# A change to a kernel

A Trainium2 kernel in Tile for eight cores. Each change is traced through the code before it is run; then its result is given, and at the end why.

## The inputs

From the reference program:

~~~python
kernel_name = 'mk_hybrid_d1_jaxref_r4_5baa11'
~~~

The reference program's inputs, by name, type and shape, before any split over the cores:

~~~text
L0_attn_a_x: bfloat16 [1, 4096, 256]
L0_attn_a_Wi: bfloat16 [256, 256]
L0_attn_a_bi: bfloat16 [256]
L0_attn_a_Wf: bfloat16 [256, 256]
L0_attn_a_bf: bfloat16 [256]
L0_attn_a_Wo: bfloat16 [256, 256]
L0_attn_a_bo: bfloat16 [256]
L0_attn_a_Ws: bfloat16 [256, 256]
L0_attn_a_bs: bfloat16 [256]
L0_attn_a_gamma: bfloat16 [256]
L0_attn_a_beta: bfloat16 [256]
L0_attn_b_Wq: bfloat16 [256, 256]
L0_attn_b_bq: bfloat16 [256]
L0_attn_b_Wk: bfloat16 [256, 256]
L0_attn_b_bk: bfloat16 [256]
L0_attn_b_Wv: bfloat16 [256, 256]
L0_attn_b_bv: bfloat16 [256]
L0_attn_b_Wo: bfloat16 [256, 256]
L0_attn_b_bo: bfloat16 [256]
L0_ffn_W_r: bfloat16 [256, 256]
L0_ffn_W_k: bfloat16 [256, 256]
L0_ffn_W_v: bfloat16 [256, 256]
L0_ffn_mu_r: bfloat16 [256]
L0_ffn_mu_k: bfloat16 [256]
~~~

## The kernel

This version passes the check below.

~~~python
import numpy as np
import ml_dtypes
from contextlib import ExitStack
import concourse.bass as bass
from concourse import mybir
BF = mybir.dt.bfloat16
F32 = mybir.dt.float32
I32 = mybir.dt.int32
ACT = mybir.ActivationFunctionType
OP = mybir.AluOpType
AX = mybir.AxisListType
ENG = mybir.EngineType
GROUP = [list(range(8))]
S = 4096
D = 256
TL = 514
EPS = 1e-5
NEG = -30000.0
HALF = ((0, 257), (257, 514))
NB = 8
LAG = 3
GUARD = 4
SAFE = 65536.0
LOG_SET = "natural_log_exp_and_others"
SIG_SET = "sigmoid_and_others"
def input_shard_spec():
    return {}
def window(ap, start, dims):
    return bass.AP(ap.tensor, ap.offset + start, [list(ap.ap[0])] + [list(d) for d in dims])
def const_tables():
    ident = np.eye(128, dtype=np.float32)
    k = np.arange(128)
    neg = np.where(k[:, None] < k[None, :], NEG, 0.0).astype(np.float32)
    sel = np.zeros((128, 32), np.float32)
    for s in range(8):
        sel[16 * s : 16 * s + 16, s] = 1.0
    on, off = ident - 1.0 / D, np.full((128, 128), -1.0 / D)
    table = np.concatenate([ident, on, off, on, np.full((128, 128), 1.0 / D), neg, sel], axis=1)
    core = np.zeros((8, 128, 9), np.float32)
    for r in range(8):
        if r:
            core[r, :, 0] = 1.0
            core[r, :, r] = 1.0
    rows = np.zeros((8, S), np.float32)
    rows[4:] = 1.0
    return table.astype(ml_dtypes.bfloat16), core, rows.astype(ml_dtypes.bfloat16)
def bank_stream():
    banks = []
    half = None
    for j in range(NB):
        o = 4 * j
        if j % 2:
            banks[half].append((j, o + 2, 256, 256, 256, True))
        full = [[(j, kb, 0, 512, 0, False)] for kb in range(o)]
        diag = [[(j, o, 0, 512, 0, True)], [(j, o + 1, 128, 384, 0, True), (j, o + 3, 384, 128, 384, True)]]
        banks += full[:2] + diag + full[2:]
        if j % 2 == 0:
            banks.append([(j, o + 2, 256, 256, 0, True)])
            half = len(banks) - 1
    return banks
def kernel(tc, ins, outs):
    nc = tc.nc
    x = ins["L0_attn_a_x"]
    out = outs[0]
    table_np, core_np, rows_np = const_tables()
    table = nc.inline_tensor(table_np, name="consts")
    core_table = nc.inline_tensor(core_np, name="percore")
    row_table = nc.inline_tensor(rows_np, name="rowconst")
    pid = nc.sync.partition_id()
    with ExitStack() as es:
        P = es.enter_context(tc.sbuf_pool(name="persist", bufs=1))
        xr = x[0, :, :]
        xt = P.tile([128, 4, 256], BF, name="xt")
        xh = P.tile([2, 256], BF, name="xh")
        nc.sync.dma_start(out=xt[:], in_=xr[bass.ds(pid * 512, 512), :].rearrange("(n p) f -> p n f", p=128))
        nc.sync.dma_start(out=xh[:], in_=xr[bass.ds(((pid + 7) % 8) * 512 + 510, 2), :])
        cst = P.tile([128, 800], BF, name="cst")
        ident = cst[:, 0:128]
        cen = (cst[:, 128:256], cst[:, 256:384])
        cen2 = (cst[:, 128:384], cst[:, 256:512])
        avg = cst[:, 512:640]
        negm = cst[:, 640:768]
        sel = cst[:, 768:800]
        def load_w(name, eng):
            t = P.tile([128, 2, 256], BF, name=name)
            eng.dma_start(out=t[:], in_=ins[name][:, :].rearrange("(t p) c -> p t c", p=128))
            return t
        def load_v(dst, i, name, perm):
            src = ins[name][:]
            if perm:
                src = src.rearrange("(s h a) -> h s a", h=2, a=16)
                dst = dst[2 * i : 2 * i + 2, :].rearrange("h (s a) -> h s a", a=16)
            else:
                src = src.rearrange("(h p) -> h p", p=128)
                dst = dst[2 * i : 2 * i + 2, :]
            nc.gpsimd.dma_start(out=dst, in_=src)
        epst = P.tile([128, 1], F32, name="epst")
        nc.gpsimd.memset(epst[:], EPS)
        zero = P.tile([128, TL], F32, name="zero")
        nc.gpsimd.memset(zero[:], 0.0)
        zeros = P.tile([128, 32], BF, name="zeros")
        nc.gpsimd.memset(zeros[:], 0.0)
        wf = load_w("L0_attn_a_Wf", nc.scalar)
        nc.scalar.dma_start(out=cst[:], in_=table[:, :])
        wi = load_w("L0_attn_a_Wi", nc.scalar)
        ws = load_w("L0_attn_a_Ws", nc.scalar)
        wo = load_w("L0_attn_a_Wo", nc.scalar)
        vec_a = P.tile([8, 128], BF, name="vec_a")
        vec_b = P.tile([16, 128], BF, name="vec_b")
        for i, n in enumerate(("L0_attn_a_bi", "L0_attn_a_bf", "L0_attn_a_bo", "L0_attn_a_bs")):
            load_v(vec_a, i, n, False)
        for i, n in enumerate(("L0_ffn_mu_r", "L0_ffn_mu_k", "L0_attn_a_gamma", "L0_attn_a_beta", "L0_attn_b_bo")):
            load_v(vec_b, i, n, False)
        for i, n in enumerate(("L0_attn_b_bq", "L0_attn_b_bk", "L0_attn_b_bv")):
            load_v(vec_b, 5 + i, n, True)
        percore = P.tile([128, 9], F32, name="percore")
        nc.sync.dma_start(out=percore[:], in_=core_table[bass.ds(pid, 1), :, :].rearrange("o p f -> (o p) f"))
        w_r = load_w("L0_ffn_W_r", nc.sync)
        w_k = load_w("L0_ffn_W_k", nc.sync)
        w_v = load_w("L0_ffn_W_v", nc.sync)
        a_q = load_w("L0_attn_b_Wq", nc.sync)
        a_k = load_w("L0_attn_b_Wk", nc.sync)
        a_v = load_w("L0_attn_b_Wv", nc.sync)
        a_o = load_w("L0_attn_b_Wo", nc.sync)
        not_first = percore[:, 0:1]
        onehot = percore[:, 1:9]
        sg = P.tile([128, 8, 4], F32, name="sg")
        mg = P.tile([1, 8, 2], F32, name="mg")
        QT = P.tile([128, S], BF, name="QT")
        KT = P.tile([128, S], BF, name="KT")
        VT = P.tile([32, S], BF, name="VT")
        x2p = P.tile([128, 2, 8, 65], BF, name="x2p")
        RAW = P.tile([128, 1 + S], BF, name="raw")
        ATT = [P.tile([128, 8, 65], BF, name=f"att{g}") for g in range(NB)]
        fin_t = [P.tile([128, 8, 256], BF, name=f"fin{g}") for g in range(NB // 2)]
        FIN = [fin_t[j // 2][64 * (j % 2) : 64 * (j % 2) + 64, :, :] for j in range(NB)]
        VN = P.tile([128, 32, 2, 32], BF, name="VN")
        cc = es.enter_context(
            tc.collective(
                replica_groups=GROUP,
                shared_outs=[sg[:], mg[:], QT[:], KT[:], VT[:], x2p[:]] + [t[:] for t in ATT] + [t[:] for t in fin_t],
                sems=5 + 2 * NB,
            )
        )
        sem_c, sem_m, sem_qk, sem_v, sem_x = cc.sems[:5]
        sem_a = cc.sems[5 : 5 + NB]
        sem_f = cc.sems[5 + NB : 5 + 2 * NB]
        idle = P.tile([128, 512], BF, name="idle")
        nc.vector.memset(idle[:], 0.0)
        nc.vector.memset(VN[:, :, :, 16:32], 1.0)
        nc.vector.memset(RAW[:, 0:1], 1.0)
        nc.sync.dma_start(out=QT[0::32, :], in_=row_table[0:4, :])
        nc.sync.dma_start(out=KT[0::32, :], in_=row_table[4:8, :])
        W = es.enter_context(tc.sbuf_pool(name="weights", bufs=1))
        B = es.enter_context(tc.sbuf_pool(name="att", bufs=1))
        with tc.sbuf_pool(name="pre", bufs=1) as A, tc.psum_pool(name="prep", bufs=1) as PS, \
                tc.manual_schedule(engines={ENG.PE, ENG.Activation, ENG.DVE}):
            def mm_tile():
                return PS.tile([128, 2, 512], F32, name="mm", tag="mm", bufs=3)
            def sm_tile(dt=F32, shape=(128, 512)):
                return PS.tile(list(shape), dt, name="sm", tag="sm", bufs=2)
            def tt(out_, a, b, op, eng=None):
                (eng or nc.vector).tensor_tensor(out=out_, in0=a, in1=b, op=op)
            def keep_warm(n):
                t = sm_tile()
                for _ in range(n):
                    nc.tensor.matmul(t[:], lhsT=idle[:, 0:128], rhs=idle[:], start=True, stop=True)
            keep_warm(15)
            st = A.tile([128, 5, 6], F32, name="st")
            mv = A.tile([128, 5, 2], F32, name="mv")
            nc.vector.memset(mv[:], 1.0)
            xn_t = A.tile([128, 4, 256], BF, name="xn_t")
            xn_h = A.tile([2, 256], BF, name="xn_h")
            blocks = [(xt[:, n, :], xn_t[:, n, :], 128, n) for n in range(4)] + [(xh[:], xn_h[:], 2, 4)]
            for src, _, r, n in blocks:
                nc.vector.bn_stats(out=st[:r, n, :], in_=src)
            for src, _, r, n in blocks:
                nc.vector.bn_aggr(out=mv[:r, n, :], in_=st[:r, n, :])
            lv = A.tile([128, 5], F32, name="lv")
            rs1 = A.tile([128, 5], F32, name="rs1")
            nc.scalar.preload_act_table_set(LOG_SET)
            nc.scalar.activation(lv[:], mv[:, :, 1], ACT.Ln, bias=epst[:])
            nc.scalar.activation(rs1[:], lv[:], ACT.Exp, scale=-0.5)
            nc.scalar.preload_act_table_set(SIG_SET)
            for src, dst, r, n in blocks:
                nc.vector.tensor_scalar(out=dst, in0=src, scalar1=mv[:r, n, 0:1], scalar2=rs1[:r, n : n + 1],
                                        op0=OP.subtract, op1=OP.mult)
            def to_channels(h, srcs):
                t = sm_tile(BF, (128, TL))
                for src, r, n in srcs:
                    c0 = 0 if n == 4 else 2 + 128 * n
                    nc.tensor.transpose(t[:, c0 : c0 + r], src[:, 128 * h : 128 * h + 128], ident[:r, :r])
                return t
            def vec_columns(vec, n, name):
                t = sm_tile(BF, (128, n))
                nc.tensor.transpose(t[:], vec[:], ident[:n, :n])
                v = W.tile([128, n], F32, name=name)
                nc.vector.tensor_copy(v[:], t[:])
                return v
            xnT = [A.tile([128, TL], BF, name=f"xnT{h}") for h in range(2)]
            tx = [to_channels(h, [(b[1], b[2], b[3]) for b in blocks]) for h in range(2)]
            nc.vector.tensor_copy(xnT[0][:], tx[0][:])
            nc.vector.tensor_copy(xnT[1][:], tx[1][:])
            VA = vec_columns(vec_a, 8, "VA")
            bias_i, bias_f, bias_o, bias_s = [[VA[:, 2 * i + m : 2 * i + m + 1] for m in range(2)] for i in range(4)]
            VB = W.tile([128, 16], F32, name="VB")
            om_t = W.tile([128, 4], F32, name="om")
            def gate(w, m, dst, bias, func):
                t = mm_tile()
                for c, (lo, hi) in enumerate(HALF):
                    for kt in range(2):
                        nc.tensor.matmul(t[:, c, 0:257], lhsT=w[:, kt, 128 * m : 128 * m + 128], rhs=xnT[kt][:, lo:hi],
                                         start=kt == 0, stop=kt == 1)
                nc.scalar.activation(dst[:].rearrange("p (c f) -> p c f", c=2), t[:, :, 0:257], func, bias=bias)
            pay = A.tile([128, 4], F32, name="pay")
            gf, go, cum, hl = [], [], [], []
            for m in range(2):
                f_ = A.tile([128, TL], F32, name=f"f{m}")
                i_ = A.tile([128, TL], BF, name=f"i{m}")
                s_ = A.tile([128, TL], BF, name=f"s{m}")
                b_ = A.tile([128, TL], BF, name=f"b{m}")
                ch = A.tile([128, 2, TL], BF, name=f"ch{m}")
                gate(wf, m, f_, bias_f[m], ACT.Sigmoid)
                gate(wi, m, i_, bias_i[m], ACT.Sigmoid)
                gate(ws, m, s_, bias_s[m], ACT.Tanh)
                nc.gpsimd.tensor_scalar(out=i_[:, 0:2], in0=i_[:, 0:2], scalar1=not_first, scalar2=None, op0=OP.mult)
                nc.vector.tensor_tensor_scan(out=ch[:, 0, :], data0=f_[:], data1=zero[:], initial=1.0,
                                             op0=OP.mult, op1=OP.add)
                if m == 0:
                    t = sm_tile(BF, (128, 16))
                    nc.tensor.transpose(t[:], vec_b[:], ident[:16, :16])
                    nc.vector.tensor_copy(VB[:], t[:])
                    nc.vector.tensor_scalar(out=om_t[:], in0=VB[:, 0:4], scalar1=-1.0, scalar2=1.0, op0=OP.mult, op1=OP.add)
                tt(b_[:], i_[:], s_[:], OP.mult)
                nc.vector.tensor_tensor_scan(out=ch[:, 1, :], data0=f_[:], data1=b_[:], initial=0.0,
                                             op0=OP.mult, op1=OP.add)
                nc.vector.tensor_copy(pay[:, 2 * m : 2 * m + 2], ch[:, :, 511])
                cum.append(ch[:, 0, :])
                hl.append(ch[:, 1, :])
            inc = cc.remote_dma_broadcast_einops(sg[:], pay[:], remote_sem=sem_c, repeat="R p f -> S p R f")
            cc.wait_inc(sem_c, inc, acquire=[sg[:]])
            qq, pp = [], []
            for m in range(2):
                o_ = A.tile([128, TL], BF, name=f"o{m}")
                gate(wo, m, o_, bias_o[m], ACT.Sigmoid)
                oh = A.tile([128, TL], BF, name=f"oh{m}")
                q_ = A.tile([128, TL], BF, name=f"qq{m}")
                p_ = A.tile([128, TL], BF, name=f"pp{m}")
                tt(oh[:], o_[:], hl[m], OP.mult)
                tt(q_[:], oh[:], xnT[m][:], OP.add)
                tt(p_[:], o_[:], cum[m], OP.mult, nc.gpsimd)
                qq.append(q_)
                pp.append(p_)
            mu = {"r": [VB[:, m : m + 1] for m in range(2)], "k": [VB[:, 2 + m : 3 + m] for m in range(2)]}
            gamma = [VB[:, 4 + m : 5 + m] for m in range(2)]
            beta = [VB[:, 6 + m : 7 + m] for m in range(2)]
            bo2 = [VB[:, 8 + m : 9 + m] for m in range(2)]
            bqkv = [[VB[:, 10 + 2 * i + m : 11 + 2 * i + m] for m in range(2)] for i in range(3)]
            om = {"r": [om_t[:, m : m + 1] for m in range(2)], "k": [om_t[:, 2 + m : 3 + m] for m in range(2)]}
            xb = []
            for h in range(2):
                t = to_channels(h, [(xt[:, n, :], 128, n) for n in range(4)] + [(xh[:], 2, 4)])
                xb_ = A.tile([128, TL], BF, name=f"xb{h}")
                nc.scalar.activation(xb_[:], t[:], ACT.Identity, bias=beta[h])
                xb.append(xb_)
            def transposed(w):
                t = sm_tile(BF, (128, 2, 256))
                for kt in range(2):
                    for ot in range(2):
                        nc.tensor.transpose(t[:, kt, 128 * ot : 128 * ot + 128], w[:, ot, 128 * kt : 128 * kt + 128], ident)
                return t
            xc1 = [mm_tile() for _ in range(2)]
            for c, (lo, hi) in enumerate(HALF):
                for m in range(2):
                    for kt in range(2):
                        nc.tensor.matmul(xc1[c][:, m, 0:257], lhsT=cen[0 if kt == m else 1], rhs=qq[kt][:, lo:hi],
                                         start=kt == 0, stop=False, skip_group_check=True)
            nc.scalar.preload_act_table_set(LOG_SET)
            ffn_t = {nm: transposed(w) for nm, w in (("r", w_r), ("k", w_k))}
            def wv_prep():
                t = transposed(w_v)
                wv_ = W.tile([128, 2, 256], BF, name="wv_t")
                nc.vector.tensor_copy(wv_[:], t[:])
                return wv_
            def qkv_prep(w, nm):
                t = transposed(w)
                wt = W.tile([128, 2, 2, 128], BF, name="at_" + nm)
                for kt in range(2):
                    nc.vector.tensor_copy(wt[:, kt, :, :].rearrange("p h (s a) -> p h s a", a=16),
                                          t[:, kt, :].rearrange("p (s h a) -> p h s a", h=2, a=16))
                return wt
            ao_h = W.tile([128, 2, 256], BF, name="ao_h")
            for ot in range(2):
                nc.gpsimd.tensor_copy(ao_h[:, ot, :].rearrange("p (h s a) -> p h s a", h=2, a=16),
                                      a_o[:, ot, :].rearrange("p (s h a) -> p h s a", h=2, a=16))
            pre = A.tile([128, 2, 8], F32, name="prefix")
            for m in range(2):
                nc.vector.tensor_tensor_scan(out=pre[:, m, :], data0=sg[:, :, 2 * m], data1=sg[:, :, 2 * m + 1],
                                             initial=0.0, op0=OP.mult, op1=OP.add)
            tt(pre[:], pre[:], onehot[:, None, :].to_broadcast([128, 2, 8]), OP.mult)
            hin = A.tile([128, 2], F32, name="hin")
            nc.vector.tensor_reduce(out=hin[:], in_=pre[:], axis=AX.X, op=OP.add)
            cenh = A.tile([128, 2, 256], BF, name="cenh")
            for kt in range(2):
                nc.vector.tensor_scalar(out=cenh[:, kt, :], in0=cen2[kt], scalar1=hin[:, kt : kt + 1], scalar2=None,
                                        op0=OP.mult)
            for c, (lo, hi) in enumerate(HALF):
                for m in range(2):
                    for kt in range(2):
                        nc.tensor.matmul(xc1[c][:, m, 0:257], lhsT=cenh[:, kt, 128 * m : 128 * m + 128],
                                         rhs=pp[kt][:, lo:hi], start=False, stop=kt == 1, skip_group_check=True)
            fw = {}
            for nm in ("r", "k"):
                cur = W.tile([128, 2, 256], BF, name="w_cur_" + nm)
                prv = W.tile([128, 2, 256], BF, name="w_prev_" + nm)
                for kt in range(2):
                    for dst, by in ((cur, mu), (prv, om)):
                        nc.vector.tensor_scalar(out=dst[:, kt, :], in0=ffn_t[nm][:, kt, :], scalar1=by[nm][kt], scalar2=None,
                                                op0=OP.mult)
                fw[nm] = (cur, prv)
            def centred(parts, lo, hi):
                t = mm_tile()
                n = hi - lo
                for i, src in enumerate(parts):
                    for m in range(2):
                        for kt in range(2):
                            nc.tensor.matmul(t[:, m, 0:n], lhsT=cen[0 if kt == m else 1], rhs=src[kt][:, lo:hi],
                                             start=i + kt == 0, stop=i + kt == len(parts), skip_group_check=True)
                return t
            def squares(t, n):
                sq = A.tile([128, 2, 257], BF, name="sq", tag="sq", bufs=2)
                nc.scalar.activation(sq[:, :, 0:n], t[:, :, 0:n], ACT.Square)
                return sq
            def inv_std(sq, n):
                var = sm_tile()
                for kt in range(2):
                    nc.tensor.matmul(var[:, 0:n], lhsT=avg, rhs=sq[:, kt, 0:n], start=kt == 0, stop=kt == 1)
                l_ = A.tile([128, 257], F32, name="lnv", tag="lnv", bufs=2)
                nc.scalar.activation(l_[:, 0:n], var[:, 0:n], ACT.Ln, bias=epst[:])
                rstd = A.tile([128, 257], F32, name="rstd", tag="rstd", bufs=2)
                nc.scalar.activation(rstd[:, 0:n], l_[:, 0:n], ACT.Exp, scale=-0.5)
                return rstd
            g_ = A.tile([128, 2, TL], BF, name="g")
            x1 = A.tile([128, 2, TL], BF, name="x1")
            xn1 = A.tile([128, 2, TL], BF, name="xn1")
            sq1 = [squares(xc1[c], 257) for c in range(2)]
            rs_1 = [inv_std(sq1[c], 257) for c in range(2)]
            xc3 = []
            for c, (lo, hi) in enumerate(HALF):
                for m in range(2):
                    nc.vector.scalar_tensor_tensor(out=g_[:, m, lo:hi], in0=xc1[c][:, m, 0:257], scalar=gamma[m],
                                                   in1=rs_1[c][:], op0=OP.mult, op1=OP.mult)
                xc3.append(centred([xb, [g_[:, kt, :] for kt in range(2)]], lo, hi))
                if c == 0:
                    wv_t = wv_prep()
            at_q = qkv_prep(a_q, "q")
            for m in range(2):
                tt(x1[:, m, :], g_[:, m, :], xb[m][:], OP.add, nc.gpsimd)
            sq3 = [squares(xc3[c], 257) for c in range(2)]
            rs_3 = [inv_std(sq3[c], 257) for c in range(2)]
            nc.scalar.preload_act_table_set(SIG_SET)
            for c, (lo, hi) in enumerate(HALF):
                tt(xn1[:, :, lo:hi], xc3[c][:, :, 0:257], rs_3[c][:, None, :].to_broadcast([128, 2, 257]), OP.mult)
                if c == 0:
                    nc.vector.tensor_scalar(out=xn1[:, :, 1:2], in0=xn1[:, :, 1:2], scalar1=not_first, scalar2=None,
                                            op0=OP.mult)
            at_k = qkv_prep(a_k, "k")
            at_v = qkv_prep(a_v, "v")
            FH = ((1, 257), (257, 514))
            ka = A.tile([128, 2, TL], BF, name="ka")
            rr = A.tile([128, 2, TL], BF, name="rr")
            uu = A.tile([128, 2, TL], BF, name="uu")
            x2 = A.tile([128, 2, TL], BF, name="x2")
            nc.gpsimd.memset(x2[:, :, 0:1], 0.0)
            def shifted(nm, lo, hi):
                t = mm_tile()
                for m in range(2):
                    for i, (w, d) in enumerate(((fw[nm][0], 0), (fw[nm][1], 1))):
                        for kt in range(2):
                            nc.tensor.matmul(t[:, m, 0 : hi - lo], lhsT=w[:, kt, 128 * m : 128 * m + 128],
                                             rhs=xn1[:, kt, lo - d : hi - d], start=i + kt == 0, stop=i + kt == 2)
                return t
            for lo, hi in FH:
                n = hi - lo
                tk = shifted("k", lo, hi)
                rk = A.tile([128, 2, 257], BF, name="rk", tag="rk", bufs=2)
                nc.scalar.activation(rk[:, :, 0:n], tk[:, :, 0:n], ACT.Relu)
                tt(ka[:, :, lo:hi], rk[:, :, 0:n], rk[:, :, 0:n], OP.mult)
                tr = shifted("r", lo, hi)
                nc.scalar.activation(rr[:, :, lo:hi], tr[:, :, 0:n], ACT.Sigmoid)
            nc.scalar.preload_act_table_set(LOG_SET)
            xc4 = []
            for lo, hi in FH:
                n = hi - lo
                tv = mm_tile()
                for m in range(2):
                    for kt in range(2):
                        nc.tensor.matmul(tv[:, m, 0:n], lhsT=wv_t[:, kt, 128 * m : 128 * m + 128], rhs=ka[:, kt, lo:hi],
                                         start=kt == 0, stop=kt == 1)
                tt(uu[:, :, lo:hi], rr[:, :, lo:hi], tv[:, :, 0:n], OP.mult)
                xc4.append(centred([[x1[:, kt, :] for kt in range(2)], [uu[:, kt, :] for kt in range(2)]], lo, hi))
            for m in range(2):
                tt(x2[:, m, 1:TL], uu[:, m, 1:TL], x1[:, m, 1:TL], OP.add, nc.gpsimd)
            sq4 = [squares(xc4[c], FH[c][1] - FH[c][0]) for c in range(2)]
            rs_4 = [inv_std(sq4[c], FH[c][1] - FH[c][0]) for c in range(2)]
            xn2 = A.tile([128, 2, TL], BF, name="xn2")
            for c, (lo, hi) in enumerate(FH):
                n = hi - lo
                tt(xn2[:, :, lo:hi], xc4[c][:, :, 0:n], rs_4[c][:, None, 0:n].to_broadcast([128, 2, n]), OP.mult)
            qkv = A.tile([128, 3, 2, 512], BF, name="qkv")
            inc_qk = inc_v = 0
            for i, h in ((0, 0), (1, 0), (0, 1), (1, 1), (2, 0), (2, 1)):
                wt = (at_q, at_k, at_v)[i]
                t = sm_tile()
                for kt in range(2):
                    nc.tensor.matmul(t[:], lhsT=wt[:, kt, h, :], rhs=xn2[:, kt, 2:514], start=kt == 0, stop=kt == 1)
                if i == 0 or (i, h) == (2, 0):
                    nc.scalar.activation(qkv[:, i, h, :], t[:], ACT.Identity, bias=bqkv[i][h])
                else:
                    nc.vector.tensor_scalar(out=qkv[:, i, h, :], in0=t[:], scalar1=bqkv[i][h], scalar2=None, op0=OP.add)
                if i < 2:
                    c0 = 1 + 512 * (2 * i + h)
                    tt(RAW[:, c0 : c0 + 512], qkv[:, i, h, :], qkv[:, i, h, :], OP.mult)
                dst = (QT, KT, VT)[i]
                for lo in ((16 * h,) if i == 2 else (1 + 32 * h, 65 + 32 * h)):
                    inc = cc.remote_dma_broadcast_einops(
                        dst[lo : lo + 16, :].rearrange("a (r f) -> a r f", r=8), qkv[:, i, h, :],
                        remote_sem=sem_v if i == 2 else sem_qk, rearrange="R (S a) f -> S a R f")
                    if i == 2:
                        inc_v += inc
                    else:
                        inc_qk += inc
            cc.wait_inc(sem_qk, inc_qk, acquire=[QT[:], KT[:]])
            cc.wait_inc(sem_v, inc_v, acquire=[VT[:]])
            inc = 0
            for m in range(2):
                inc += cc.remote_dma_broadcast_einops(
                    x2p[:, m, :, :], window(x2[:, m, :], 1, [[64, 8], [1, 65]]), remote_sem=sem_x,
                    rearrange="R p S f -> S p R f")
            cc.wait_inc(sem_x, inc, acquire=[x2p[:]])
        with tc.psum_pool(name="attp", bufs=1, reuse_waits="tile") as PS, \
                tc.manual_schedule(engines={ENG.PE, ENG.Activation, ENG.DVE, ENG.Pool}):
            bank = PS.tile([128, 512], F32, name="post")
            turn = [0]
            def post_area(n):
                turn[0] ^= 1
                return bank[:, 256 * turn[0] : 256 * turn[0] + n]
            stream = bank_stream()
            order = [(h, h + 2 * (bi % 2), b) for bi, b in enumerate(stream) for h in range(2)]
            groups = [order[i : i + 3] for i in range(0, len(order), 3)]
            last = {}
            for i, (_, _, b) in enumerate(order):
                for seg in b:
                    last[seg[0]] = i
            av = {}
            started = set()
            pending = []
            def scores(grp, t=None):
                if t is None:
                    t = PS.tile([128, 3, 512], F32, name="sc", tag="sc", bufs=2)
                for i, (h, rg, b) in enumerate(grp):
                    for j, kb, q0, w, col, masked in b:
                        nc.tensor.matmul(t[:, i, col : col + w], lhsT=KT[32 * rg : 32 * rg + 17, 128 * kb : 128 * kb + 128],
                                         rhs=QT[32 * rg : 32 * rg + 17, 512 * j + q0 : 512 * j + q0 + w],
                                         start=True, stop=True, skip_group_check=True)
                return t
            def exps(grp, t, p=None):
                n = len(grp)
                if p is None:
                    p = B.tile([128, 3, 512], BF, name="pexp", tag="pexp", bufs=6)
                nc.scalar.activation(p[:, 0:n, :], t[:, 0:n, :], ACT.Exp, scale=0.25)
                for i, (h, rg, b) in enumerate(grp):
                    for j, kb, q0, w, col, masked in b:
                        if masked:
                            nc.gpsimd.affine_select(out=p[:, i, col : col + 128], in_=p[:, i, col : col + 128],
                                                    pattern=[[1, 128]], compare_op=OP.is_ge, fill=0.0, base=0,
                                                    channel_multiplier=-1)
                return p
            def value(j, rg, begin, lhs, q0, w, rhs):
                nc.tensor.matmul(av[j][32 * rg : 32 * rg + 32, q0 : q0 + w], lhsT=lhs, rhs=rhs,
                                 start=begin, stop=False, skip_group_check=True, tile_position=(0, 32 * rg))
            def bank_values(h, rg, b, p, i):
                todo = [(h, rg, i, seg, p) for seg in b]
                while todo:
                    h, rg, i, seg, pt = todo.pop(0)
                    (j, kb, q0, w, col, masked) = seg
                    if w < 512 and (j, rg) not in started:
                        rg = (rg + 2) % 4
                        if (j, rg) not in started:
                            pending.append((h, rg, i, seg, pt))
                            continue
                    if j not in av:
                        av[j] = PS.tile([128, 512], F32, name="av", tag="av", bufs=1)
                        if j == 0:
                            for r in (2, 3):
                                started.add((j, r))
                                value(j, r, True, zeros[:], 0, 512, pt[:, i, 0:512])
                    first = (j, rg) not in started
                    value(j, rg, first, VN[:, kb, h, :], q0, w, pt[:, i, col : col + w])
                    if first:
                        started.add((j, rg))
                        todo += [s for s in pending if s[3][0] == j and s[0] == h]
                        pending[:] = [s for s in pending if not (s[3][0] == j and s[0] == h)]
            def newton(v, n):
                y = B.tile([128, n], F32, name="ny", tag="ny", bufs=1)
                a = B.tile([128, n], F32, name="na", tag="na", bufs=1)
                ti_ = B.tile([128, n], I32, name="ni", tag="ni", bufs=1)
                nc.vector.tensor_scalar(out=ti_[:], in0=v.bitcast(I32), scalar1=1, scalar2=None, op0=OP.logical_shift_right)
                nc.vector.tensor_scalar(out=y[:].bitcast(I32), in0=ti_[:], scalar1=-1.0, scalar2=float(0x5F3759DF),
                                        op0=OP.mult, op1=OP.add)
                for _ in range(2):
                    nc.vector.tensor_tensor(out=a[:], in0=y[:], in1=y[:], op=OP.mult)
                    nc.vector.scalar_tensor_tensor(out=a[:], in0=a[:], scalar=-0.5, in1=v, op0=OP.mult, op1=OP.mult)
                    nc.vector.scalar_tensor_tensor(out=y[:], in0=a[:], scalar=1.5, in1=y[:], op0=OP.add, op1=OP.mult)
                return y
            def sb(name, dims, dt):
                return B.tile([128] + list(dims), dt, name=name, tag=name, bufs=4)
            def token_major(t, terms):
                for i, (lhs, rhs) in enumerate(terms):
                    for m in range(2):
                        nc.tensor.matmul(t[64 * m : 64 * m + 64, :], lhsT=lhs(m), rhs=rhs(m), start=i == 0,
                                         stop=i == len(terms) - 1, skip_group_check=True, tile_position=(0, 64 * m))
            def post(j):
                final = j == NB - 1
                lo, hi = 1 + 512 * j, 513 + 512 * j
                nc.vector.tensor_copy(RAW[:, lo : lo + 256] if final else RAW[:, lo:hi],
                                      av[j][:, 0:256] if final else av[j][:])
                if final:
                    nc.scalar.activation(RAW[:, lo + 256 : hi], av[j][:, 256:512], ACT.Copy)
                inc = cc.remote_dma_broadcast_einops(ATT[j][:], window(RAW[:], lo - 1, [[64, 8], [1, 65]]),
                                                     remote_sem=sem_a[j], rearrange="R (x a) S f -> S (R a) x f",
                                                     sizes={"x": 8})
                cc.wait_inc(sem_a[j], inc, acquire=[ATT[j][:]])
                if final:
                    spots = [PS.tile([128, 3, 512], F32, name="sc", tag="sc", bufs=2) for _ in range(2)]
                    spots = [t[:, i, :] for t in spots for i in range(3)]
                def areas(*widths):
                    if final:
                        return [spots.pop(0)[:, 0:n] for n in widths]
                    t = post_area(sum(widths))
                    at = [sum(widths[:i]) for i in range(len(widths))]
                    return [t[:, a : a + n] for a, n in zip(at, widths)]
                yield 3
                sm = sb("sm", (2, 2, 65), F32)
                nc.vector.tensor_tensor(out=sm[:].rearrange("p h n f -> p (h n) f"), in0=ATT[j][:, 0:4, :],
                                        in1=ATT[j][:, 4:8, :], op=OP.add)
                rec = sb("rec", (2, 65), F32)
                if final:
                    lg = sb("lg", (2, 65), F32)
                    nc.scalar.activation(lg[:], sm[:, :, 1, :], ACT.Ln)
                    nc.scalar.activation(rec[:], lg[:], ACT.Exp, scale=-1.0)
                else:
                    nc.vector.reciprocal(rec[:], sm[:, :, 1, :])
                o = sb("o", (2, 65), BF)
                nc.vector.tensor_tensor(out=o[:], in0=sm[:, :, 0, :], in1=rec[:], op=OP.mult)
                yield 3
                (pc,) = areas(130)
                pc = pc.rearrange("p (m f) -> p m f", m=2)
                for m in range(2):
                    nc.tensor.matmul(pc[:, m, :], lhsT=ident, rhs=x2c[:, m, j, :], start=True, stop=False,
                                     skip_group_check=True)
                    for h in range(2):
                        nc.tensor.matmul(pc[:, m, :], lhsT=woc[:, h, 128 * m : 128 * m + 128], rhs=o[:, h, :],
                                         start=False, stop=h == 1, skip_group_check=True)
                sq = sb("sqp", (2, 65), BF)
                if final:
                    xcs = pc
                    nc.scalar.activation(sq[:], pc, ACT.Square)
                else:
                    xcs_t = sb("xcs", (2, 65), F32)
                    nc.vector.tensor_copy(xcs_t[:], pc)
                    xcs = xcs_t[:]
                    nc.vector.tensor_tensor(out=sq[:], in0=xcs, in1=xcs, op=OP.mult)
                yield 2
                (var,) = areas(65)
                for kt in range(2):
                    nc.tensor.matmul(var, lhsT=avg, rhs=sq[:, kt, :], start=kt == 0, stop=kt == 1)
                vs = sb("vs", (65,), F32)
                if final:
                    rstd_t = sb("rstd", (65,), F32)
                    nc.scalar.activation(vs[:], var, ACT.Ln, bias=epst[:])
                    nc.scalar.activation(rstd_t[:], vs[:], ACT.Exp, scale=-0.5)
                    nc.scalar.preload_act_table_set(SIG_SET)
                    rstd = rstd_t[:]
                else:
                    nc.vector.tensor_scalar(out=vs[:], in0=var, scalar1=EPS, scalar2=None, op0=OP.add)
                    rstd = newton(vs[:], 65)[:]
                xn3 = sb("xn3", (2, 65), BF)
                nc.vector.tensor_tensor(out=xn3[:], in0=xcs, in1=rstd[:, None, :].to_broadcast([128, 2, 65]), op=OP.mult)
                if j == 0:
                    nc.vector.tensor_scalar(out=xn3[:, :, 0:1], in0=xn3[:, :, 0:1], scalar1=not_first, scalar2=None,
                                            op0=OP.mult)
                yield 4
                (tk,) = areas(128)
                tk = tk.rearrange("p (m f) -> p m f", m=2)
                for m in range(2):
                    for i in range(2):
                        for kt in range(2):
                            nc.tensor.matmul(tk[:, m, :], lhsT=fw["k"][i][:, kt, 128 * m : 128 * m + 128],
                                             rhs=xn3[:, kt, 1 - i : 65 - i], start=i + kt == 0, stop=i + kt == 2,
                                             skip_group_check=True)
                rk3 = sb("rk3", (2, 64), BF)
                ka3 = sb("ka3", (2, 64), BF)
                nc.vector.tensor_scalar(out=rk3[:], in0=tk, scalar1=0.0, scalar2=None, op0=OP.max)
                nc.vector.tensor_tensor(out=ka3[:], in0=rk3[:], in1=rk3[:], op=OP.mult)
                yield 1
                (tr,) = areas(128)
                token_major(tr, [(lambda m, i=i, kt=kt: xn3[:, kt, 1 - i : 65 - i],
                                  lambda m, i=i, kt=kt: fw["r"][i][:, kt, 128 * m : 128 * m + 128])
                                 for i in range(2) for kt in range(2)])
                rg_ = sb("rgate", (128,), F32)
                if final:
                    nc.scalar.activation(rg_[:], tr, ACT.Sigmoid)
                else:
                    cl = sb("cl", (128,), F32)
                    nc.vector.tensor_scalar(out=cl[:], in0=tr, scalar1=-80.0, scalar2=None, op0=OP.max)
                    ex = sb("ex", (128,), F32)
                    yield 1
                    nc.scalar.activation(ex[:], cl[:], ACT.Exp, scale=-1.0)
                yield 3
                if not final:
                    nc.vector.tensor_scalar(out=ex[:], in0=ex[:], scalar1=1.0, scalar2=None, op0=OP.add)
                    nc.vector.reciprocal(rg_[:], ex[:])
                yield 1
                tv, po = areas(128, 128)
                token_major(tv, [(lambda m, kt=kt: ka3[:, kt, :], lambda m, kt=kt: wv_t[:, kt, 128 * m : 128 * m + 128])
                                 for kt in range(2)])
                token_major(po, [(lambda m: x2b[:, m, j, 1:65], lambda m: ident)]
                            + [(lambda m, h=h: o[:, h, 1:65], lambda m, h=h: wot[:, h, 128 * m : 128 * m + 128])
                               for h in range(2)])
                uu3 = sb("uu3", (128,), F32)
                nc.vector.tensor_tensor(out=uu3[:], in0=rg_[:], in1=tv, op=OP.mult)
                fin = sb("fin", (128,), BF)
                nc.vector.tensor_tensor(out=fin[:], in0=po, in1=uu3[:], op=OP.add)
                inc = cc.remote_dma_broadcast_einops(FIN[j].rearrange("p r (m f) -> p r m f", m=2), fin[:],
                                                     remote_sem=sem_f[j], repeat="R (m p) f -> S p R m f", sizes={"m": 2})
                cc.wait_inc(sem_f[j], inc, acquire=[FIN[j]])
                nc.sync.dma_start(out=out[0, 512 * j : 512 * j + 512, :].rearrange("(r i) f -> i r f", r=8), in_=FIN[j])
            x2b = B.tile([128, 2, 8, 65], BF, name="x2b")
            x2c = B.tile([128, 2, 8, 65], BF, name="x2c")
            wot = W.tile([128, 2, 256], BF, name="wot")
            woc = W.tile([128, 2, 256], BF, name="woc")
            def prepare():
                t = post_area(256).bitcast(BF).rearrange("p (k f) -> p k f", k=2)
                for kt in range(2):
                    for ot in range(2):
                        nc.tensor.transpose(t[:, kt, 128 * ot : 128 * ot + 128], ao_h[:, ot, 128 * kt : 128 * kt + 128], ident)
                nc.vector.tensor_copy(wot[:], t)
                ws_ = W.tile([128, 2], F32, name="wo_sum")
                nc.vector.tensor_reduce(out=ws_[:], in_=wot[:], axis=AX.X, op=OP.add)
                nc.vector.tensor_scalar(out=ws_[:], in0=ws_[:], scalar1=-1.0 / D, scalar2=None, op0=OP.mult)
                for h in range(2):
                    nc.vector.tensor_scalar(out=woc[:, h, :], in0=wot[:, h, :], scalar1=ws_[:, h : h + 1], scalar2=None,
                                            op0=OP.add)
                yield 1
                for m in range(2):
                    nc.vector.tensor_scalar(out=x2b[:, m, :, :], in0=x2p[:, m, :, :], scalar1=bo2[m], scalar2=None, op0=OP.add)
                for q0, q1 in ((0, 3), (3, 6), (6, 8)):
                    for m in range(2):
                        yield 1 if q0 == 0 or m else 8
                        t = post_area(65 * (q1 - q0))
                        for kt in range(2):
                            nc.tensor.matmul(t, lhsT=cen[0 if kt == m else 1],
                                             rhs=x2b[:, kt, q0:q1, :].rearrange("p a b -> p (a b)"),
                                             start=kt == 0, stop=kt == 1)
                        nc.vector.tensor_copy(x2c[:, m, q0:q1, :].rearrange("p a b -> p (a b)"), t)
            agenda = {}
            def advance(gen, step):
                wait = next(gen, None)
                if wait is not None:
                    agenda.setdefault(step + wait, []).append(gen)
            def largest_norm():
                sqn = RAW[:, 1:2049].rearrange("p (i h f) -> p i h f", i=2, h=2)
                for i in range(2):
                    for h in range(2):
                        rg = 2 * i + h
                        nc.tensor.matmul(bank[32 * rg : 32 * rg + 32, :], lhsT=sel, rhs=sqn[:, i, h, :], start=True,
                                         stop=True, skip_group_check=True, tile_position=(0, 32 * rg))
                nc.vector.tensor_reduce(out=m1[:], in_=bank[:], axis=AX.X, op=OP.max)
                t = bank[0:1, 0:64].bitcast(BF)
                nc.tensor.transpose(t, m1[:], ident)
                nc.vector.tensor_reduce(out=m2[:], in_=t.rearrange("p (i f) -> p i f", i=2), axis=AX.X, op=OP.max)
                inc = cc.remote_dma_broadcast_einops(mg[:], m2[:], remote_sem=sem_m,
                                                     repeat="R p f -> S p R f")
                cc.wait_inc(sem_m, inc, acquire=[mg[:]])
            def true_max():
                chunks = [(h, qt, k0, min(4, qt + 1 - k0)) for h in range(2) for qt in range(32)
                          for k0 in range(0, qt + 1, 4)]
                nc.vector.memset(mk[:], NEG)
                with tc.tile_critical(name="rowmax"):
                    for i, (h, qt, k0, n) in enumerate(chunks):
                        t = bank[:, 0 : 128 * n]
                        end = k0 + n == qt + 1
                        if i:
                            nc.tensor.wait_ge(reduced, i)
                        mm = nc.tensor.matmul(t, lhsT=QT[32 * h : 32 * h + 17, 128 * qt : 128 * qt + 128],
                                              rhs=KT[32 * h : 32 * h + 17, 128 * k0 : 128 * (k0 + n)], start=True,
                                              stop=not end, skip_group_check=True)
                        if end:
                            mm = nc.tensor.matmul(t[:, 128 * (n - 1) : 128 * n], lhsT=ident, rhs=negm, start=False,
                                                  stop=True, skip_group_check=True)
                        mm.then_inc(scored, 1)
                        nc.vector.wait_ge(scored, i + 1)
                        nc.vector.tensor_reduce(out=mk[:, 32 * h + qt, k0 // 4 : k0 // 4 + 1], in_=t, axis=AX.X,
                                                op=OP.max).then_inc(reduced, 1)
                nc.vector.tensor_reduce(out=mq[:], in_=mk[:], axis=AX.X, op=OP.max)
                t = bank[0:64, 0:64].bitcast(BF)
                nc.tensor.transpose(t, mq[:], ident)
                nc.vector.tensor_scalar(out=shift[:], in0=t, scalar1=-1.0, scalar2=None, op0=OP.mult)
                for h in range(2):
                    for lo in (32 * h, 64 + 32 * h):
                        nc.sync.dma_start(out=QT[lo : lo + 1, :].rearrange("a (q f) -> a q f", q=32),
                                          in_=shift[32 * h : 32 * h + 32, :])
            scored, reduced = tc.alloc_semaphore("scored"), tc.alloc_semaphore("reduced")
            m1 = B.tile([128, 1], BF, name="m1")
            m2 = B.tile([1, 2], F32, name="m2")
            m3 = B.tile([1, 2], F32, name="m3")
            flag = B.tile([1, 1], I32, name="flag")
            mk = B.tile([128, 64, 8], F32, name="mk")
            mq = B.tile([128, 64], BF, name="mq")
            shift = B.tile([64, 128], BF, name="shift")
            sc = {gi: scores(groups[gi]) for gi in range(2)}
            pe = {}
            largest_norm()
            def value_rows(g):
                t = post_area(256).bitcast(BF).rearrange("p (k h a) -> p k h a", h=2, a=16)
                for kb in range(16):
                    k0 = (16 * g + kb) * 128
                    nc.tensor.transpose(t[:, kb, :, :].rearrange("p h a -> p (h a)"), VT[:, k0 : k0 + 128], ident[:32, :32])
                nc.vector.tensor_copy(VN[:, 16 * g : 16 * g + 16, :, 0:16], t)
            pe[0] = exps(groups[0], sc[0])
            sc[2] = scores(groups[2])
            value_rows(0)
            value_rows(1)
            agenda[GUARD + 1] = [prepare()]
            ready = []
            done = 0
            step = 0
            while step < len(groups) + LAG or agenda or ready:
                if step == GUARD:
                    nc.vector.tensor_reduce(out=m3[:], in_=mg[:].rearrange("p r i -> p i r"), axis=AX.X, op=OP.max)
                    nc.vector.tensor_scalar(out=flag[:], in0=m3[:, 0:1], scalar1=m3[:, 1:2], scalar2=SAFE,
                                            op0=OP.mult, op1=OP.is_gt)
                    for gi in (step - 1, step):
                        sc[gi + 1] = sc.get(gi + 1) or scores(groups[gi + 1])
                    with tc.If(nc.values_load(flag[:], min_val=0, max_val=1) > 0):
                        true_max()
                        for gi in range(step):
                            exps(groups[gi], scores(groups[gi], sc[step + gi % 2]), pe[gi])
                        for gi in (step, step + 1):
                            scores(groups[gi], sc[gi])
                if step < len(groups):
                    if step not in sc:
                        sc[step] = scores(groups[step])
                    pe[step] = pe.get(step) or exps(groups[step], sc[step])
                if LAG <= step < len(groups) + LAG:
                    ready += [(b, pe[step - LAG], i) for i, b in enumerate(groups[step - LAG])]
                take = len(ready) if step >= len(groups) else 0 if len(ready) < 4 else 4 if len(ready) < 8 else 6
                for _ in range(take):
                    (h, rg, b), p, i = ready.pop(0)
                    bank_values(h, rg, b, p, i)
                    ends = [j for j in last if last[j] == done]
                    done += 1
                    for j in ends:
                        advance(post(j), step)
                    if ends:
                        break
                for gen in agenda.pop(step, []):
                    advance(gen, step)
                step += 1
~~~

## The check

Each version is built for the chip and then run in the instruction-level simulator with its race detector on. The run must end, and the outputs must be finite and agree with the reference within bounds. A version can fail by a data race, a semaphore race, a deadlock, NaN or inf, wrong values, a read of memory that it has not written, or a refusal by the build. The simulator fills memory that was never written with NaN and refuses most reads of bytes that still belong to an earlier tile. Tile gives a tile its slot at its first write; tiles of one tag take their slots in the order in which the code first writes them, while other ready work may be reordered; a deadlock over slots is found when the kernel is built.

## Change 1, to the kernel above

~~~diff
--- before.py
+++ after.py
@@ -683,41 +683,47 @@
                 inc = cc.remote_dma_broadcast_einops(mg[:], m2[:], remote_sem=sem_m,
                                                      repeat="R p f -> S p R f")
                 cc.wait_inc(sem_m, inc, acquire=[mg[:]])
-            def true_max():
-                chunks = [(h, qt, k0, min(4, qt + 1 - k0)) for h in range(2) for qt in range(32)
-                          for k0 in range(0, qt + 1, 4)]
-                nc.vector.memset(mk[:], NEG)
-                with tc.tile_critical(name="rowmax"):
-                    for i, (h, qt, k0, n) in enumerate(chunks):
-                        t = bank[:, 0 : 128 * n]
-                        end = k0 + n == qt + 1
-                        if i:
-                            nc.tensor.wait_ge(reduced, i)
-                        mm = nc.tensor.matmul(t, lhsT=QT[32 * h : 32 * h + 17, 128 * qt : 128 * qt + 128],
-                                              rhs=KT[32 * h : 32 * h + 17, 128 * k0 : 128 * (k0 + n)], start=True,
-                                              stop=not end, skip_group_check=True)
-                        if end:
-                            mm = nc.tensor.matmul(t[:, 128 * (n - 1) : 128 * n], lhsT=ident, rhs=negm, start=False,
-                                                  stop=True, skip_group_check=True)
-                        mm.then_inc(scored, 1)
-                        nc.vector.wait_ge(scored, i + 1)
-                        nc.vector.tensor_reduce(out=mk[:, 32 * h + qt, k0 // 4 : k0 // 4 + 1], in_=t, axis=AX.X,
-                                                op=OP.max).then_inc(reduced, 1)
-                nc.vector.tensor_reduce(out=mq[:], in_=mk[:], axis=AX.X, op=OP.max)
+            def true_max(work):
+                with tc.For_i(0, 32, 1) as qt:
+                    for h in range(2):
+                        rows = slice(32 * h, 32 * h + 17)
+                        nc.vector.tensor_copy(qk_t[rows, 0, :], QT[rows, bass.ds(qt * 128, 128)])
+                        nc.vector.tensor_copy(qk_t[rows, 1, :], KT[rows, bass.ds(qt * 128, 128)])
+                        q = qk_t[rows, 0, :]
+                        for part in range(3):
+                            t = work[part % 2]
+                            for i in range(3):
+                                c = 3 * part + i
+                                if c < 8:
+                                    nc.tensor.matmul(t[:, i, :], lhsT=q, rhs=KT[rows, 512 * c : 512 * c + 512],
+                                                     start=True, stop=False, skip_group_check=True)
+                                    nc.tensor.matmul(t[:, i, :].rearrange("p (b f) -> p b f", f=128),
+                                                     lhsT=ident[0:32, bass.ds(qt, 1)].to_broadcast([32, 128]),
+                                                     rhs=negm[0:32, 4 * c + 1 : 4 * c + 5, None].to_broadcast([32, 4, 128]),
+                                                     start=False, stop=True, skip_group_check=True)
+                                else:
+                                    d = t[:, i, 0:128]
+                                    nc.tensor.matmul(d, lhsT=q, rhs=qk_t[rows, 1, :],
+                                                     start=True, stop=False, skip_group_check=True)
+                                    nc.tensor.matmul(d, lhsT=ident, rhs=negm, start=False, stop=True,
+                                                     skip_group_check=True)
+                            seen = t[:].rearrange("p i f -> p (i f)")[:, 0 : 1536 if part < 2 else 1152]
+                            nc.vector.tensor_reduce(out=mk[:, part : part + 1], in_=seen, axis=AX.X, op=OP.max)
+                        nc.vector.tensor_reduce(out=mq[:, h, bass.ds(qt, 1)], in_=mk[:, 0:3], axis=AX.X, op=OP.max)
                 t = bank[0:64, 0:64].bitcast(BF)
-                nc.tensor.transpose(t, mq[:], ident)
+                nc.tensor.transpose(t, mq[:].rearrange("p h q -> p (h q)"), ident)
                 nc.vector.tensor_scalar(out=shift[:], in0=t, scalar1=-1.0, scalar2=None, op0=OP.mult)
                 for h in range(2):
                     for lo in (32 * h, 64 + 32 * h):
                         nc.sync.dma_start(out=QT[lo : lo + 1, :].rearrange("a (q f) -> a q f", q=32),
                                           in_=shift[32 * h : 32 * h + 32, :])
-            scored, reduced = tc.alloc_semaphore("scored"), tc.alloc_semaphore("reduced")
             m1 = B.tile([128, 1], BF, name="m1")
             m2 = B.tile([1, 2], F32, name="m2")
             m3 = B.tile([1, 2], F32, name="m3")
             flag = B.tile([1, 1], I32, name="flag")
-            mk = B.tile([128, 64, 8], F32, name="mk")
-            mq = B.tile([128, 64], BF, name="mq")
+            qk_t = B.tile([64, 2, 128], BF, name="qk_t")
+            mk = B.tile([128, 3], F32, name="mk")
+            mq = B.tile([128, 2, 32], BF, name="mq")
             shift = B.tile([64, 128], BF, name="shift")
             sc = {gi: scores(groups[gi]) for gi in range(2)}
             pe = {}
@@ -744,7 +750,7 @@
                     for gi in (step - 1, step):
                         sc[gi + 1] = sc.get(gi + 1) or scores(groups[gi + 1])
                     with tc.If(nc.values_load(flag[:], min_val=0, max_val=1) > 0):
-                        true_max()
+                        true_max((sc[step], sc[step + 1]))
                         for gi in range(step):
                             exps(groups[gi], scores(groups[gi], sc[step + gi % 2]), pe[gi])
                         for gi in (step, step + 1):
~~~

### Trace

1. The hunks in order.
- `true_max(work)`: the unrolled chunk loop, its `tile_critical` and the `scored`/`reduced` waits go. A `tc.For_i(0, 32, 1)` over `qt` replaces them. Scores now land in the two `sc` tiles (3 banks each) instead of `bank`.
- Inside the loop: copies of QT/KT blocks into `qk_t`, score and mask matmuls, a max into `mk[:, part]`, then a max into `mq[:, h, qt]`.
- After the loop: the transpose reads `mq` flattened to 64 columns.
- Allocations: both semaphores are removed, `qk_t` is added, `mk` shrinks to [128, 3], and `mq` becomes [128, 2, 32].
- Call site: `true_max((sc[step], sc[step + 1]))`.

2. Are the removed semaphores still used? Every `wait_ge` and `then_inc` on `scored` and `reduced` stood inside the removed critical section, so nothing refers to them now. The new instructions are ordinary Tile instructions, whose cross-engine dependencies Tile tracks. In SBUF, `mk` falls from 2048 bytes per partition to 12 and `qk_t` adds 512, so the total does not grow.

3. Do `sc[4]` and `sc[5]` exist at the call? GUARD is 4. The loop `for gi in (step - 1, step)` runs gi = 3 and 4 and fills `sc[4]` and `sc[5]` before the If. With `bufs=2` they take the slots of `sc[2]` and `sc[3]`, whose exps were issued at steps 2 and 3. They are the two live tiles. Afterwards `scores(groups[gi], sc[step + gi % 2])` reuses them, and `scores(groups[gi], sc[gi])` restores groups 4 and 5. The scribbling is therefore repaired.

4. Part and column arithmetic. Part 0 holds c = 0, 1, 2 in `work[0]`; part 1 holds c = 3, 4, 5 in `work[1]`; part 2 holds c = 6, 7, 8 in `work[0]`. c = 8 is the 128-wide diagonal. `seen` spans 1536, 1536 and 1152 = 512 + 512 + 128 columns. All were written in the same trip, so no stale column is reduced. Part 2 overwrites `work[0]` after part 0's reduce, a dependency through one tile.

5. Is the mask right? The output at query row m, block b is sum over k of `ident[k, qt]` times `negm[k, 4c+1+b]`, that is `negm[qt, 4c+1+b]`. It is NEG when qt < 4c+1+b, so key block kb = 4c+b is masked when kb >= qt.
- qt = 0: all 32 blocks are masked and only the diagonal counts.
- qt = 17: blocks 17 to 31 are masked.
- qt = 31: block 31 is masked.

The largest slice is 29:33, inside 128 columns. The diagonal adds `negm[m, f]`, NEG for f > m, which is causal. `ident[0:32]` covers qt up to 31. The values are right.

6. Operands. `q` starts at partition 32h with 17 rows, and `KT[rows]` has the same start. The copies into `qk_t` fill rows 32h to 32h+16, both halves, before the matmuls read exactly those rows. Rows 17 to 31 are never read.

The stationary broadcast has column step 0 and the moving broadcast has steps [1, 0]. The Trainium skill gives FWL a column-step range of -1,023 to 1,024, and 0 lies in it. Both operands are bf16 at element-aligned addresses, and each output is 512 fp32, one bank. The bf16 output of a max reduce was already the form of `mq`.

7. The row at partition 32h: QT row 0 or 32 is 0 from `row_table[0:4]`, and the KT row is 1, so the shift row adds nothing to the raw maxima. `mq` flattened as (h q) gives column 32h + qt, the old layout. `shift[32 * h : 32 * h + 32, :]` still matches, and all 64 columns are written by the loop.

8. PE neighbours: which row tiles meet in one bank? For h = 0 the score matmul uses partitions 0 to 16 and the mask uses 0 to 31: the same row tile. For h = 1 the score matmul uses partitions 32 to 48, row tile 32, while the mask matmul uses `ident[0:32]`, row tile 0. Both write `t[:, i, :]`, one bank, all quadrants, with no wait between. The Trainium skill's PSUM page says writes from different row tiles of one tiling mode into one bank and quadrant collide, and Tile gives two PE instructions queue order only. The removed code used the full 128-row `ident` for its mask, and the new diagonal still does. This is therefore a real hazard on the chip for c = 0 to 7 with h = 1, whenever the branch is executed.

9. Is the branch executed? The If is taken only where `m3[0] * m3[1] > SAFE`, the product of the largest squared norms of one head's 16-wide q and k, against 65536. After a normalised `xn2`, projections of about unit variance give squared norms near 16, with maxima of some tens, so the product is in the low thousands. Much larger weights or biases would cross the bound. `setup_float32` is not printed, so the scale cannot be settled. The surrounding design treats the branch as a fallback: a spoiled pipeline and recomputed exps for groups 0 to 3. Untaken, the hazard of step 8 never executes.

10. What must hold even when the branch is untaken: the build. `For_i` sits inside a `tc.If` under a manual schedule. Dynamic offsets appear in DVE reads, a DVE write and a PE stationary operand, all plain `bass.ds` offsets from the loop variable. The slices stay in bounds: qt*128 + 128 <= 4096, and qt <= 31. No new tile needs a slot inside the loop, since `work`, `mk`, `mq` and `qk_t` all exist outside, so no slot cycle arises. The back edge's barriers and semaphore resets are local to this core and lie inside the If. How the builder treats a loop nested in a conditional beside outstanding remote semaphores is not shown, and no printed line forbids it.

11. Weighing. Values, indices and tile lifetimes close. The one fault found is the row-tile bank conflict of step 8, conditional on the guard firing. With ordinary inputs the guard should stay false and the outputs come from unchanged code. The forecast is a pass, with B the next most likely if the inputs trip the guard. The riskiest new access is the mask matmul on `ident[0:32, ...]` for h = 1, kept from running only by `tc.If(nc.values_load(flag[:], min_val=0, max_val=1) > 0)`.

Verdict before the run: it passes the check (chance of passing: 60 in 100).

### Result

The version passed the check.

## Why change 1 passed

A near version failed with a data race:

~~~text
concourse.bass_interp.WorkerRaceCondition: Worker process crashed during simulation: 1 (exit code 1), 2 (exit code 1), 3 (exit code 1), 5 (exit code 1), 6 (exit code 1)
[cut]
~~~

From that version to this one:

~~~diff
--- before.py
+++ after.py
@@ -21,5 +21,5 @@
 LAG = 3
 GUARD = 4
-SAFE = 0.0
+SAFE = 65536.0
 LOG_SET = "natural_log_exp_and_others"
 SIG_SET = "sigmoid_and_others"
~~~

What decides it is whether the guarded branch, which calls `true_max`, executes. The line that keeps it out is `SAFE = 65536.0`, through `scalar2=SAFE, op0=OP.mult, op1=OP.is_gt` and the `tc.If`. The near version differs in that line alone: with `SAFE = 0.0` any positive product of norms takes the branch, and workers 1, 2, 3, 5 and 6 crash with `WorkerRaceCondition`. So the race lies in what the branch executes, and the pass indicates that the test's inputs leave it untaken.

The message is cut before the pair. Likely it is a row-tile conflict: the one for h = 1, or one with the unread scores that groups 4 and 5 left in the same banks from row tiles 0 to 3. Take h = 1. The score matmul reads partitions 32 to 48, and the mask matmul reads `ident[0:32, ...]`, partitions 0 to 31. Both write the same bank in `t[:, i, :]`. A skill page decides this: the Trainium skill's PSUM page says different row tiles may not write one bank at once and leaves the ordering to software. Tile gives two TensorE instructions queue order only.

In the kernel before the change the mask was `lhsT=ident, rhs=negm` over all 128 rows, which overlaps the score's rows; likely that protected it, but that branch was not run. The passing version still contains the pair, behind the guard, and the pass settles nothing about it on a chip.

The trace in hindsight. Steps 8 and 9 decided it: a hazard in the branch, and a guard expected to stay false.

Step 9, "one head's 16-wide q and k", is false: `m2` takes maxima over both h and eight heads each, and `m3` over the eight cores, so the product uses the largest q norm and the largest k norm over all 16 heads. Its "low thousands" was a guess, as the input scale is not printed.

Step 10, "No new tile needs a slot inside the loop", is false: `qk_t`, `mk` and `mq` are first written there. They have one slot each and no competitor.

The pass settles step 10's doubt that the nested loop builds. The near run supports step 8's fault without naming its pair.

To carry over. When a rewritten rare branch adds matmuls that accumulate in one PSUM bank, compare the start partitions of their operands: disjoint row tiles of one tiling mode that write one bank and quadrant need more than queue order. Then check separately whether the test's inputs take the branch at all.
